# Clipped QKV attention, quantised context product and top-two LoRA feed-forward block

A Trainium2 kernel in raw Bass, and a series of changes to it. Each change is traced through the code, then its result is given.

Every compute engine walks the list `ORDER` of (stage, tile) pairs and runs the stages that it has, over four tiles of 128 rows. The tensor engine projects, transposes and multiplies into two `G`, two `T` and two `SC` PSUM buffers; `bank_uses` gives each use a slot and a running number, which the `*_full` and `*_free` semaphores count. The vector engine does clipping, norms and routing, the scalar engine copies and exponentials, and gpsimd reciprocal roots and context quantisation, with counting semaphores such as `q1_ready` for their products. One SBUF buffer serves as `r1`, `r2`, `r3` and `qd` in stages O, G and I, and `last_read` with `r_free()` records its latest reader for the next writer.

## The inputs

The reference program's inputs, by name, type and shape:

~~~text
x: float32 [2, 256, 512]
ctx_4096: float32 [2, 512, 512]
L0_attn_w_qkv: float32 [1536, 512]
L0_attn_q_ln_w: float32 [512]
L0_attn_q_ln_b: float32 [512]
L0_attn_k_ln_w: float32 [512]
L0_attn_k_ln_b: float32 [512]
L0_attn_w_out: float32 [512, 512]
L0_xattn_x1_scale: float32 [1]
L0_xattn_x1_zp: float32 [1]
L0_xattn_x2_scale: float32 [1]
L0_xattn_x2_zp: float32 [1]
L0_ffn_W_base: float32 [512, 512]
L0_ffn_b_base: float32 [512]
L0_ffn_W_router: float32 [8, 512]
L0_ffn_A: float32 [8, 16, 512]
L0_ffn_B: float32 [8, 512, 16]
~~~

## The kernel

This version passes the check below.

~~~python
import numpy as np
import concourse.bass as bass
from concourse import mybir
from contextlib import ExitStack
P = 128
B, S, D = 2, 256, 512
TILES = B * S // P
QT = S // P
KT = D // P
H = 32
DH = D // H
PARTS = 6
PR = PARTS * DH
AUG = 32
HG = 8
NG = H // HG
VW = 32
E = 8
R = 16
ER = E * R
CTX = 512
CT = CTX // P
CLIP = 8.0
EPS = 1e-5
LORA_SCALE = 2.0
MASKED = -1e30
QMAX = 255.0
CENTRE = 128.0
ROUND = 1.5 * 2.0 ** 23
ORDER = [("A", 0), ("N", 0), ("A", 1), ("B", 0), ("N", 1), ("C", 0), ("A", 2), ("E", 0), ("B", 1), ("N", 2), ("C", 1),
         ("F", 0), ("A", 3), ("O", 0), ("E", 1), ("B", 2), ("N", 3), ("C", 2), ("S", 0), ("G", 0), ("F", 1), ("E", 2),
         ("B", 3), ("C", 3), ("O", 1), ("H", 0), ("G", 1), ("F", 2), ("E", 3), ("I", 0), ("O", 2), ("S", 1), ("H", 1),
         ("G", 2), ("F", 3), ("I", 1), ("O", 3), ("H", 2), ("G", 3), ("I", 2), ("H", 3), ("I", 3)]
def bank_uses(keys, slots):
    return {key: (i % slots, i // slots + 1) for i, key in enumerate(keys)}
def blocks_of(t):
    return [(k, k == t) for k in range(t - t % QT, t + 1)]
def build(nc, xT, xrow, wqkvT, ln, woT, ctx4, scal, wbT, arT, loraB, identf, identb, maskc, kaug, qaug, mcols, iota, out):
    fp32, bf16, u32 = mybir.dt.float32, mybir.dt.bfloat16, mybir.dt.uint32
    ALU = mybir.AluOpType
    ACT = mybir.ActivationFunctionType
    AX = mybir.AxisListType
    ctx = ExitStack()
    with ctx:
        def sb(name, shape, dt=fp32):
            return ctx.enter_context(nc.sbuf_tensor(name, shape, dt))
        def pb(name, shape, dt=fp32):
            return ctx.enter_context(nc.psum_tensor(name, shape, dt))
        def sem(name):
            return ctx.enter_context(nc.semaphore(name))
        xT_s = sb("xT_s", [P, TILES, KT, P])
        x_s = sb("x_s", [P, TILES, D])
        wqkv_s = sb("wqkv_s", [P, 3, KT, D])
        ln_s = sb("ln_s", [P, 5, D])
        wo_s = sb("wo_s", [P, KT, D])
        ctx_s = sb("ctx_s", [P, CT, D])
        q2_s = sb("q2_s", [P, 2, CT, D], bf16)
        wb_s = sb("wb_s", [P, KT, D])
        ar_s = sb("ar_s", [P, KT, E + ER])
        lb_s = sb("lb_s", [ER, D])
        idf = sb("idf", [P, P])
        idb = sb("idb", [P, P], bf16)
        mask_s = sb("mask_s", [P, 2, P], bf16)
        ones_b = sb("ones_b", [P, P], bf16)
        qaug_s = sb("qaug_s", [P, QT, P], bf16)
        iota_s = sb("iota_s", [P, E])
        scal_s = sb("scal_s", [P, 4])
        a12 = sb("a12", [P, 2])
        inv_s = sb("inv_s", [P, 2])
        s12 = sb("s12", [P, 1])
        kaa = sb("kaa", [P, 1])
        halfs = sb("halfs", [P, 2])
        kst = sb("kst", [P, QT, H, P], bf16)
        qst = sb("qst", [P, 2, H, P], bf16)
        vaug = sb("vaug", [P, TILES, H, VW])
        lin = sb("lin", [P, 2, D])
        nrm = sb("nrm", [P, 2, D])
        res = sb("res", [P, 2, D])
        stk = sb("stk", [P, 2, H, PR], bf16)
        st6 = sb("st6", [P, 2, 6])
        mv = sb("mv", [P, 2, 2, 2])
        rs2 = sb("rs2", [P, 2, 2])
        ve2 = sb("ve2", [P, 2])
        mx = sb("mx", [P, H])
        md = sb("md", [P, H])
        mtok = sb("mtok", [P, TILES, NG, AUG], bf16)
        mT = sb("mT", [P, P], bf16)
        PTN = 4
        pt = sb("pt", [P, PTN, HG, P])
        osb = sb("osb", [P, 2, D])
        rsum = sb("rsum", [P, 2, H // 2])
        att = sb("att", [P, D])
        attT = sb("attT", [P, KT, P])
        r1 = r2 = r3 = qd = sb("r1", [P, D])
        x1 = x2 = x3 = x_s
        stl = sb("stl", [P, 3, 6])
        mvl = sb("mvl", [P, 3, 2])
        vel = sb("vel", [P, 3, 1])
        rsl = sb("rsl", [P, 3, 1])
        q1b = sb("q1b", [P, D], bf16)
        junk = sb("junk", [P, D], bf16)
        rsq = sb("rsq", [P, 1])
        arq = sb("arq", [P, 1])
        q1T = sb("q1T", [P, KT, P], bf16)
        colc = sb("colc", [P, 2, D])
        xb = sb("xb", [P, 2, D])
        x2T = sb("x2T", [P, 2, KT, P])
        lg = sb("lg", [P, 2, E + ER])
        top = sb("top", [P, 8])
        idx = sb("idx", [P, 8], u32)
        idxf = sb("idxf", [P, 2])
        dl = sb("dl", [P, 1])
        ex = sb("ex", [P, 1])
        den = sb("den", [P, 1])
        w01 = sb("w01", [P, 2])
        wsel = sb("wsel", [P, 2, E])
        hw = sb("hw", [P, E, R])
        hwT = sb("hwT", [P, P])
        G = [pb(f"G{i}", [P, D]) for i in range(2)]
        T = [pb(f"T{i}", [P, D]) for i in range(2)]
        SC = [pb(f"SC{i}", [P, 2 * D]) for i in range(2)]
        gkeys, tkeys, skeys = [], [], []
        for st, t in ORDER:
            if st == "A":
                gkeys += [("A", t, j) for j in range(3)]
            if st == "B":
                tkeys += [("B", t, j, g) for j in range(2) for g in range(NG)]
            if st == "C":
                skeys += [("C", t, g) for g in range(NG * (1 + t % QT))]
                tkeys += [("M", t)]
            if st == "E":
                tkeys += [("E", t, 0), ("E", t, 1)]
                skeys += [("E", t, g, k) for g in range(NG) for k in range(len(blocks_of(t)))]
            if st == "F":
                tkeys += [("F", t, 0), ("F", t, 1), ("FT", t)]
            if st == "O":
                gkeys += [("O", t)]
            if st == "S":
                gkeys += [("S", t)]
            if st == "G":
                tkeys += [("G", t)]
                gkeys += [("G", t)]
            if st == "H":
                tkeys += [("H", t)]
                gkeys += [("H", t)]
            if st == "I":
                gkeys += [("I", t)]
                tkeys += [("I", t)]
        guse, tuse, suse = bank_uses(gkeys, 2), bank_uses(tkeys, 2), bank_uses(skeys, 2)
        g_full, g_free = [sem(f"g_full{i}") for i in range(2)], [sem(f"g_free{i}") for i in range(2)]
        t_full, t_free = [sem(f"t_full{i}") for i in range(2)], [sem(f"t_free{i}") for i in range(2)]
        s_full, s_free = [sem(f"s_full{i}") for i in range(2)], [sem(f"s_free{i}") for i in range(2)]
        ld_x = [sem(f"ld_x{t}") for t in range(TILES)]
        ld_w = [sem(f"ld_w{j}") for j in range(3)]
        names = ("ln id mask kaug qaug mcols xrow wo ctx scal wb ar lb iota").split()
        ld = {n: sem("ld_" + n) for n in names}
        prod = ("const_ready lin_ready v_ready st_ready mv_ready ve_ready rstd_ready n1_ready n2_ready c1_ready r_ready c2_ready "
                "c3_ready stack_ready vones qaug_ready max_ready m1 m2 m3 m4 mT_ready maug_ready exp_ready pv_done "
                "o_ready rsum_ready att_ready attT_ready r1_ready stl_ready mvl_ready vel_ready rsl_ready x1_ready "
                "qd1 qd2 qd3 q1_ready rowsum_ready arq_ready q1T_ready col_ready t1_ready r2_ready x2_ready "
                "xb_ready x2T_ready lg_ready top_ready idx_ready idxf_ready dl_ready ex_ready den_ready w_ready w0_ready w1_ready "
                "ws0 ws1 wsel_ready hw_ready hwT_ready r3_ready x3_ready out_done inv_ready q2a q2b q2_ready sc1 sc2 "
                "qk_transposed wt_done lbias").split()
        s = {n: sem(n) for n in prod}
        block = ctx.enter_context(nc.Block())
        @block.sync
        def _(sp):
            def load(dst, src, signal):
                sp.dma_start(dst, src).then_inc(signal, 16)
            load(xT_s[:, 0, :, :], xT[0], ld_x[0])
            load(scal_s[:, :], scal, ld["scal"])
            for j in range(3):
                load(wqkv_s[:, j, :, :], wqkvT[j], ld_w[j])
            load(ln_s[:, :, :], ln, ld["ln"])
            load(idf[:, :], identf, ld["id"])
            load(idb[:, :], identb, ld["id"])
            load(mask_s[:, :, :], maskc, ld["mask"])
            load(qaug_s[P - AUG:P, :, :], qaug, ld["qaug"])
            load(xT_s[:, 1, :, :], xT[1], ld_x[1])
            load(kst[P - AUG:P, :, :, :], kaug, ld["kaug"])
            for t in range(TILES):
                load(mtok[:, t, :, :], mcols[t % QT], ld["mcols"])
            for t in range(2, TILES):
                load(xT_s[:, t, :, :], xT[t], ld_x[t])
            load(iota_s[:, :], iota, ld["iota"])
            load(x_s[:, :, :], xrow, ld["xrow"])
            load(wo_s[:, :, :], woT, ld["wo"])
            load(ctx_s[:, :, :], ctx4[0], ld["ctx"])
            load(ar_s[:, :, :], arT, ld["ar"])
            load(wb_s[:, :, :], wbT, ld["wb"])
            load(lb_s[:, :], loraB, ld["lb"])
            sp.wait_ge(s["q2_ready"], CT)
            load(ctx_s[:, :, :], ctx4[1], ld["ctx"])
            for t in range(TILES):
                sp.wait_ge(s["x3_ready"], t + 1)
                sp.dma_start(out[t], x3[:, t, :]).then_inc(s["out_done"], 16)
            sp.wait_ge(s["out_done"], 16 * TILES)
        nblk, grp_of, n, m = {}, [], 0, 0
        exp_tiles = [t for st, t in ORDER if st == "E"]
        for t in exp_tiles:
            for g in range(NG):
                for k in range(len(blocks_of(t))):
                    nblk[t, g, k] = n
                    grp_of.append(m)
                    n += 1
                m += 1
        def scores_done(eng, t):
            for g in range(NG - 2, NG):
                for k in range(len(blocks_of(t))):
                    eng.wait_ge(s_full[suse["E", t, g, k][0]], suse["E", t, g, k][1])
        @block.tensor
        def _(pe):
            def begin(full, free, use):
                slot, n = use
                if n > 1:
                    pe.wait_ge(free[slot], n - 1)
                return slot
            def done(free, use):
                pe.wait_ge(free[use[0]], use[1])
            def project(bank, lhs, rhs, kts, stop=True):
                for kt in range(kts):
                    last = nc.tensor.matmul(bank, lhs[:, kt, :], rhs[:, kt, :], start=kt == 0, stop=stop and kt == kts - 1)
                return last
            def stage_a(t):
                pe.wait_ge(ld_x[t], 16)
                for j in range(3):
                    if t == 0:
                        pe.wait_ge(ld_w[j], 16)
                    i = begin(g_full, g_free, guse["A", t, j])
                    project(G[i][:, :], xT_s[:, t, :, :], wqkv_s[:, j, :, :], KT).then_inc(g_full[i], 1)
            def stage_b(t):
                if t == 0:
                    pe.wait_ge(ld["id"], 32)
                for j in range(2):
                    pe.wait_ge(s["c3_ready"], 2 * t + j + 1)
                    for g in range(NG):
                        i = begin(t_full, t_free, tuse["B", t, j, g])
                        tb = T[i][:, :].bitcast(bf16)
                        for c in range(HG):
                            last = nc.tensor.transpose(tb[0:PR, c * P:(c + 1) * P], stk[:, j, g * HG + c, :], idb[:, :])
                        last.then_inc(t_full[i], 1)
            def stage_c(t):
                qt = t % QT
                per = HG // (1 + qt)
                if t == 0:
                    pe.wait_ge(ld["mask"], 16)
                    pe.wait_ge(ld["kaug"], 16)
                pe.wait_ge(s["qaug_ready"], t + 1)
                for j in range(2):
                    for g in range(NG):
                        done(t_free, tuse["B", t, j, g])
                for u in range(H // per):
                    i = begin(s_full, s_free, suse["C", t, u])
                    for bank in range(2):
                        cols = SC[i][:, bank * D:(bank + 1) * D].rearrange("p (h k) -> p h k", k=P * (1 + qt))
                        hb = per // 2
                        nc.tensor.matmul(cols[:, :, qt * P:(qt + 1) * P], idb[:, :],
                                         mask_s[:, 0:1, :].broadcast_to([P, hb, P]), start=True, stop=False,
                                         skip_group_check=True)
                        for c in range(hb):
                            h = u * per + bank * hb + c
                            last = nc.tensor.matmul(cols[:, c, :].rearrange("p (a k) -> p a k", k=P), qst[:, t % 2, h, :], kst[:, 0:qt + 1, h, :],
                                                    start=False, stop=c == hb - 1, skip_group_check=True)
                    last.then_inc(s_full[i], 1)
                pe.wait_ge(s["m4"], t + 1)
                i = begin(t_full, t_free, tuse["M", t])
                nc.tensor.transpose(T[i][:, :].bitcast(bf16)[:, 0:P], mtok[:, t, :, :].rearrange("p g c -> p (g c)"),
                                    idb[:, :]).then_inc(t_full[i], 1)
            def stage_e(t):
                pe.wait_ge(s["maug_ready"], t + 1)
                done(g_free, guse["A", t, 2])
                pe.wait_ge(s["const_ready"], 1)
                blks = blocks_of(t)
                def scores(g):
                    for k, (kt, diagonal) in enumerate(blks):
                        i = begin(s_full, s_free, suse["E", t, g, k])
                        for bank in range(2):
                            cols = SC[i][:, bank * D:(bank + 1) * D].rearrange("p (h q) -> p h q", q=P)
                            if diagonal:
                                nc.tensor.matmul(cols[:, :, :], idb[:, :],
                                                 mask_s[:, 1:2, :].broadcast_to([P, HG // 2, P]), start=True,
                                                 stop=False, skip_group_check=True)
                            for c in range(HG // 2):
                                h = g * HG + bank * (HG // 2) + c
                                last = nc.tensor.matmul(cols[:, c, :], kst[:, kt % QT, h, :], qst[:, t % 2, h, :],
                                                        start=not diagonal, stop=(not diagonal) or c == HG // 2 - 1,
                                                        skip_group_check=True)
                        last.then_inc(s_full[i], 1)
                def values(g):
                    if g % 2 == 0:
                        begin(t_full, t_free, tuse["E", t, g // 2])
                    i = tuse["E", t, g // 2][0]
                    for k in range(len(blks)):
                        done(s_free, suse["E", t, g, k])
                    for quad in range(2):
                        for k, (kt, _) in enumerate(blks):
                            for c in range(4):
                                col = (g % 2) * 2 + quad
                                last = nc.tensor.matmul(T[i][VW * c:VW * (c + 1), col * P:(col + 1) * P],
                                                        vaug[:, kt, g * HG + quad * 4 + c, :],
                                                        pt[:, nblk[t, g, k] % PTN, quad * 4 + c, :],
                                                        start=k == 0, stop=k == len(blks) - 1, skip_group_check=True)
                    last.then_inc(s["pv_done"] if g % 2 == 0 else t_full[i], 1)
                scores(0)
                for g in range(NG):
                    if g + 1 < NG:
                        scores(g + 1)
                    values(g)
            def stage_f(t):
                for half in range(2):
                    done(t_free, tuse["E", t, half])
                    i = begin(t_full, t_free, tuse["F", t, half])
                    for c in range(4):
                        last = nc.tensor.transpose(T[i][:, c * P:(c + 1) * P], osb[:, half, c * P:(c + 1) * P], idf[:, :])
                    last.then_inc(t_full[i], 1)
                for half in range(2):
                    done(t_free, tuse["F", t, half])
                i = begin(t_full, t_free, tuse["FT", t])
                for c in range(KT):
                    last = nc.tensor.transpose(T[i][:, c * P:(c + 1) * P], att[:, c * P:(c + 1) * P], idf[:, :])
                last.then_inc(t_full[i], 1)
            def stage_o(t):
                if t == 0:
                    pe.wait_ge(ld["wo"], 16)
                done(t_free, tuse["FT", t])
                i = begin(g_full, g_free, guse["O", t])
                project(G[i][:, :], attT, wo_s, KT).then_inc(g_full[i], 1)
            def stage_s(b):
                pe.wait_ge(s["q2_ready"], CT * (b + 1))
                pe.wait_ge(s["const_ready"], 1)
                i = begin(g_full, g_free, guse["S", b])
                for kt in range(CT):
                    last = nc.tensor.matmul(G[i][:, :], ones_b[:, :], q2_s[:, b, kt, :], start=kt == 0, stop=kt == CT - 1)
                last.then_inc(g_full[i], 1)
            def stage_g(t):
                pe.wait_ge(s["q1_ready"], t + 1)
                i = begin(t_full, t_free, tuse["G", t])
                for c in range(KT):
                    last = nc.tensor.transpose(T[i][:, :].bitcast(bf16)[:, c * P:(c + 1) * P], q1b[:, c * P:(c + 1) * P], idb[:, :])
                last.then_inc(t_full[i], 1)
                done(t_free, tuse["G", t])
                i = begin(g_full, g_free, guse["G", t])
                project(G[i][:, :], q1T, q2_s[:, t // QT, :, :], CT).then_inc(g_full[i], 1)
            def stage_h(t):
                pe.wait_ge(s["x2_ready"], t + 1)
                i = begin(t_full, t_free, tuse["H", t])
                for c in range(KT):
                    last = nc.tensor.transpose(T[i][:, c * P:(c + 1) * P], x2[:, t, c * P:(c + 1) * P], idf[:, :])
                last.then_inc(t_full[i], 1)
                if t == 0:
                    pe.wait_ge(ld["ar"], 16)
                done(t_free, tuse["H", t])
                i = begin(g_full, g_free, guse["H", t])
                project(G[i][:, 0:E + ER], x2T[:, t % 2, :, :], ar_s, KT).then_inc(g_full[i], 1)
            def stage_i(t):
                if t == 0:
                    pe.wait_ge(ld["wb"], 16)
                    pe.wait_ge(ld["lb"], 16)
                i = begin(g_full, g_free, guse["I", t])
                project(G[i][:, :], x2T[:, t % 2, :, :], wb_s, KT, stop=False)
                pe.wait_ge(s["hw_ready"], t + 1)
                j = begin(t_full, t_free, tuse["I", t])
                nc.tensor.transpose(T[j][:, 0:P], hw[:, :, :].rearrange("p e r -> p (e r)"), idf[:, :]).then_inc(t_full[j], 1)
                done(t_free, tuse["I", t])
                nc.tensor.matmul(G[i][:, :], hwT[:, :], lb_s[:, :], start=False, stop=True).then_inc(g_full[i], 1)
            stages = {"A": stage_a, "B": stage_b, "C": stage_c, "E": stage_e, "F": stage_f, "O": stage_o, "S": stage_s,
                      "G": stage_g, "H": stage_h, "I": stage_i}
            for st, t in ORDER:
                if st in stages:
                    stages[st](t)
        @block.vector
        def _(dve):
            def full(sems, use):
                dve.wait_ge(sems[use[0]], use[1])
                return use[0]
            def tile_stats(n, src):
                nc.vector.bn_stats(stl[:, n, :], src).then_inc(s["stl_ready"], 1)
                count["stl"] += 1
                dve.wait_ge(s["stl_ready"], count["stl"])
                nc.vector.bn_aggr(mvl[:, n, :], stl[:, n, :]).then_inc(s["mvl_ready"], 1)
            def normalise(n, dst, src, signal):
                count["rsl"] += 1
                dve.wait_ge(s["rsl_ready"], count["rsl"])
                nc.vector.tensor_scalar(dst, src, mvl[:, n, 0:1], rsl[:, n, 0:1], ALU.subtract, ALU.mult).then_inc(signal, 1)
            count = {"stl": 0, "rsl": 0}
            last_read = []
            def r_free():
                if last_read:
                    dve.wait_ge(*last_read[-1])
            def stage_a(t):
                if t == 0:
                    dve.wait_ge(ld["scal"], 16)
                    nc.vector.reciprocal(inv_s[:, :], scal_s[:, :].rearrange("p (a c) -> p a c", c=2)[:, :, 0]).then_inc(s["inv_ready"], 1)
                    dve.wait_ge(s["inv_ready"], 1)
                    nc.vector.memset(ones_b[:, :], 1.0)
                    nc.vector.memset(halfs[:, :], -0.5)
                    nc.vector.memset(vaug[:, :, :, DH:VW], 0.0).then_inc(s["vones"], 1)
                    dve.wait_ge(s["vones"], 1)
                    nc.vector.memset(vaug[:, :, :, DH:DH + 1], 1.0).then_inc(s["const_ready"], 1)
                sl = t % 2
                for j in range(2):
                    i = full(g_full, guse["A", t, j])
                    if t >= 1:
                        dve.wait_ge(s["n1_ready"], 2 * (t - 1) + j + 1)
                    nc.vector.tensor_scalar(lin[:, j, :], G[i][:, :], -CLIP, CLIP, ALU.max, ALU.min).then_inc(g_free[i], 1)
                    dve.wait_ge(g_free[i], guse["A", t, j][1])
                    nc.vector.bn_stats(st6[:, j, :], lin[:, j, :]).then_inc(s["st_ready"], 1)
                    dve.wait_ge(s["st_ready"], 2 * t + j + 1)
                    if t >= 2:
                        dve.wait_ge(s["n2_ready"], 2 * (t - 2) + j + 1)
                    nc.vector.bn_aggr(mv[:, sl, j, :], st6[:, j, :]).then_inc(s["mv_ready"], 1)
                i = full(g_full, guse["A", t, 2])
                nc.vector.tensor_scalar(vaug[:, t, :, 0:DH], G[i][:, :].rearrange("p (h d) -> p h d", d=DH),
                                        -CLIP, CLIP, ALU.max, ALU.min).then_inc(g_free[i], 1)
            def stage_n(t):
                sl = t % 2
                for j in range(2):
                    if t >= 1:
                        dve.wait_ge(s["c1_ready"], 2 * (t - 1) + j + 1)
                    dve.wait_ge(s["mv_ready"], 2 * t + j + 1)
                    if t == 0:
                        dve.wait_ge(s["lbias"], 1)
                    nc.vector.scalar_tensor_tensor(nrm[:, j, :], lin[:, j, :], mv[:, sl, j, 0:1], ln_s[:, 2 * j, :],
                                                   ALU.subtract, ALU.mult).then_inc(s["n1_ready"], 1)
                for j in range(2):
                    dve.wait_ge(s["n1_ready"], 2 * t + j + 1)
                    dve.wait_ge(s["rstd_ready"], 2 * t + j + 1)
                    nc.vector.scalar_tensor_tensor(nrm[:, j, :], nrm[:, j, :], rs2[:, sl, j:j + 1], ln_s[:, 2 * j + 1, :],
                                                   ALU.mult, ALU.add).then_inc(s["n2_ready"], 1)
                for j in range(2):
                    c1at, c2at, c3at = (2, 0, 1) if j == 0 else (0, 3, 4)
                    v = nrm[:, j, :].rearrange("p (h d) -> p h d", d=DH)
                    r = res[:, j, :].rearrange("p (h d) -> p h d", d=DH)
                    dve.wait_ge(s["c1_ready"], 2 * t + j + 1)
                    nc.vector.tensor_tensor(r, v, stk[:, j, :, c1at * DH:(c1at + 1) * DH], ALU.subtract).then_inc(s["r_ready"], 1)
                for j in range(2):
                    c1at, c2at, c3at = (2, 0, 1) if j == 0 else (0, 3, 4)
                    r = res[:, j, :].rearrange("p (h d) -> p h d", d=DH)
                    dve.wait_ge(s["c2_ready"], 2 * t + j + 1)
                    nc.vector.tensor_tensor(stk[:, j, :, c3at * DH:(c3at + 1) * DH], r,
                                            stk[:, j, :, c2at * DH:(c2at + 1) * DH], ALU.subtract).then_inc(s["c3_ready"], 1)
            def stage_b(t):
                if t >= 2:
                    scores_done(dve, t - 2)
                for g in range(NG):
                    i = full(t_full, tuse["B", t, 1, g])
                    nc.vector.tensor_copy(qst[0:PR, t % 2, g * HG:(g + 1) * HG, :],
                                          T[i][:, :].bitcast(bf16)[0:PR, :].rearrange("p (h q) -> p h q", q=P)).then_inc(t_free[i], 1)
            def stage_c(t):
                qt = t % QT
                per = HG // (1 + qt)
                for u in range(H // per):
                    i = full(s_full, suse["C", t, u])
                    nc.vector.tensor_reduce(mx[:, u * per:(u + 1) * per],
                                            SC[i][:, :].rearrange("p (h k) -> p h k", h=per), AX.X, ALU.max).then_inc(s_free[i], 1)
                dve.wait_ge(s_free[i], suse["C", t, u][1])
                dve.wait_ge(s_free[1 - i], suse["C", t, u - 1][1])
                if t == 0:
                    dve.wait_ge(ld["mcols"], 16 * TILES)
                m_v = mx[:, :].rearrange("p (g c) -> p g c", c=HG)
                d_v = md[:, :].rearrange("p (g c) -> p g c", c=HG)
                nc.vector.tensor_scalar(mtok[:, t, :, 0:HG], m_v, -1.0, None, ALU.mult).then_inc(s["m1"], 1)
                dve.wait_ge(s["m1"], t + 1)
                nc.vector.scalar_tensor_tensor(d_v, m_v, -1.0, mtok[:, t, :, 0:HG], ALU.mult, ALU.subtract).then_inc(s["m2"], 1)
                dve.wait_ge(s["m2"], t + 1)
                nc.vector.tensor_copy(mtok[:, t, :, HG:2 * HG], d_v).then_inc(s["m3"], 1)
                dve.wait_ge(s["m3"], t + 1)
                nc.vector.tensor_tensor(mtok[:, t, :, 2 * HG:3 * HG], d_v, mtok[:, t, :, HG:2 * HG], ALU.subtract).then_inc(s["m4"], 1)
                i = full(t_full, tuse["M", t])
                nc.vector.tensor_copy(mT[:, :], T[i][:, :].bitcast(bf16)[:, 0:P]).then_inc(t_free[i], 1)
                dve.wait_ge(t_free[i], tuse["M", t][1])
                for g in range(NG):
                    last = nc.vector.tensor_copy(qst[P - AUG:P, t % 2, g * HG:(g + 1) * HG, :],
                                                 mT[AUG * g:AUG * (g + 1), :].unsqueeze(1).broadcast_to([AUG, HG, P]))
                last.then_inc(s["maug_ready"], 1)
            def stage_e(t):
                for half in range(2):
                    i = full(t_full, tuse["E", t, half])
                    if t >= 1:
                        dve.wait_ge(t_full[tuse["F", t - 1, half][0]], tuse["F", t - 1, half][1])
                    nc.vector.tensor_copy(osb[:, half, :], T[i][:, :]).then_inc(t_free[i], 1)
            def stage_f(t):
                for half in range(2):
                    i = full(t_full, tuse["F", t, half])
                    o = T[i][:, :].rearrange("p (h c) -> p h c", c=VW)
                    nc.vector.reciprocal(rsum[:, half, :], o[:, :, DH]).then_inc(s["rsum_ready"], 1)
                    dve.wait_ge(s["rsum_ready"], 2 * t + half + 1)
                    if t >= 1:
                        dve.wait_ge(t_full[tuse["FT", t - 1][0]], tuse["FT", t - 1][1])
                    nc.vector.tensor_tensor(att[:, half * 256:(half + 1) * 256].rearrange("p (h d) -> p h d", d=DH),
                                            o[:, :, 0:DH], rsum[:, half, :].unsqueeze(2).broadcast_to([P, H // 2, DH]),
                                            ALU.mult).then_inc(t_free[i], 1)
            def stage_o(t):
                i = full(g_full, guse["O", t])
                if t == 0:
                    dve.wait_ge(ld["xrow"], 16)
                r_free()
                nc.vector.tensor_tensor(r1[:, :], G[i][:, :], x_s[:, t, :], ALU.add).then_inc(g_free[i], 1)
                dve.wait_ge(g_free[i], guse["O", t][1])
                tile_stats(0, r1[:, :])
                normalise(0, x1[:, t, :], r1[:, :], s["x1_ready"])
                dve.wait_ge(s["x1_ready"], t + 1)
                nc.vector.tensor_scalar(qd[:, :], x1[:, t, :], inv_s[:, 0:1], scal_s[:, 1:2], ALU.mult, ALU.add).then_inc(s["qd1"], 1)
                dve.wait_ge(s["qd1"], t + 1)
                nc.vector.tensor_scalar(qd[:, :], qd[:, :], QMAX, ROUND, ALU.min, ALU.add).then_inc(s["qd2"], 1)
                dve.wait_ge(s["qd2"], t + 1)
                if t >= 1:
                    dve.wait_ge(s["rowsum_ready"], t)
                    dve.wait_ge(t_full[tuse["G", t - 1][0]], tuse["G", t - 1][1])
                nc.vector.tensor_scalar(q1b[:, :], qd[:, :], ROUND, -(ROUND + CENTRE), ALU.max, ALU.add).then_inc(s["q1_ready"], 1)
                last_read.append((s["q1_ready"], t + 1))
            def stage_s(b):
                if b == 0:
                    z = scal_s[:, :].rearrange("p (a c) -> p a c", c=2)
                    nc.vector.tensor_scalar(a12[:, :], z[:, :, 1], -1.0, CENTRE, ALU.mult, ALU.add).then_inc(s["sc1"], 1)
                    nc.vector.tensor_tensor(s12[:, :], scal_s[:, 0:1], scal_s[:, 2:3], ALU.mult).then_inc(s["sc1"], 1)
                    dve.wait_ge(s["sc1"], 2)
                    nc.vector.tensor_scalar(kaa[:, :], a12[:, 0:1], a12[:, 1:2], float(CTX), ALU.mult, ALU.mult).then_inc(s["sc2"], 1)
                    dve.wait_ge(s["sc2"], 1)
                i = full(g_full, guse["S", b])
                nc.vector.tensor_scalar(colc[:, b, :], G[i][:, :], a12[:, 0:1], kaa[:, :], ALU.mult, ALU.add).then_inc(g_free[i], 1)
            def stage_g(t):
                b = t // QT
                dve.wait_ge(s["rowsum_ready"], t + 1)
                nc.vector.tensor_tensor(arq[:, :], rsq[:, :], a12[:, 1:2], ALU.mult).then_inc(s["arq_ready"], 1)
                dve.wait_ge(s["arq_ready"], t + 1)
                i = full(g_full, guse["G", t])
                dve.wait_ge(g_free[guse["S", b][0]], guse["S", b][1])
                r_free()
                nc.vector.scalar_tensor_tensor(r2[:, :], G[i][:, :], arq[:, :], colc[:, b, :], ALU.add, ALU.add).then_inc(g_free[i], 1)
                dve.wait_ge(g_free[i], guse["G", t][1])
                nc.vector.scalar_tensor_tensor(r2[:, :], r2[:, :], s12[:, :], x1[:, t, :], ALU.mult, ALU.add).then_inc(s["r2_ready"], 1)
                dve.wait_ge(s["r2_ready"], t + 1)
                tile_stats(1, r2[:, :])
                normalise(1, x2[:, t, :], r2[:, :], s["x2_ready"])
                last_read.append((s["x2_ready"], t + 1))
            def stage_h(t):
                i = full(g_full, guse["H", t])
                sl = t % 2
                nc.vector.tensor_copy(lg[:, sl, :], G[i][:, 0:E + ER]).then_inc(g_free[i], 1)
                dve.wait_ge(g_free[i], guse["H", t][1])
                nc.vector.max(top[:, :], lg[:, sl, 0:E]).then_inc(s["top_ready"], 1)
                dve.wait_ge(s["top_ready"], t + 1)
                if t >= 1:
                    dve.wait_ge(s["ex_ready"], t)
                nc.vector.tensor_tensor(dl[:, :], top[:, 1:2], top[:, 0:1], ALU.subtract).then_inc(s["dl_ready"], 1)
                nc.vector.max_index(idx[:, :], top[:, :], lg[:, sl, 0:E]).then_inc(s["idx_ready"], 1)
                dve.wait_ge(s["idx_ready"], t + 1)
                nc.vector.tensor_copy(idxf[:, :], idx[:, 0:2]).then_inc(s["idxf_ready"], 1)
                dve.wait_ge(s["ex_ready"], t + 1)
                nc.vector.tensor_scalar(den[:, :], ex[:, :], 1.0, 1.0 / LORA_SCALE, ALU.add, ALU.mult).then_inc(s["den_ready"], 1)
                dve.wait_ge(s["den_ready"], t + 1)
                nc.vector.reciprocal(w01[:, 0:1], den[:, :]).then_inc(s["w0_ready"], 1)
                dve.wait_ge(s["w0_ready"], t + 1)
                nc.vector.tensor_tensor(w01[:, 1:2], w01[:, 0:1], ex[:, :], ALU.mult).then_inc(s["w1_ready"], 1)
                dve.wait_ge(s["w1_ready"], t + 1)
                dve.wait_ge(s["idxf_ready"], t + 1)
                for j in range(2):
                    nc.vector.tensor_scalar(wsel[:, j, :], iota_s[:, :], idxf[:, j:j + 1], w01[:, j:j + 1],
                                            ALU.is_equal, ALU.mult).then_inc(s["ws0"], 1)
                dve.wait_ge(s["ws0"], 2 * t + 2)
                nc.vector.tensor_tensor(wsel[:, 0, :], wsel[:, 0, :], wsel[:, 1, :], ALU.add).then_inc(s["wsel_ready"], 1)
                dve.wait_ge(s["wsel_ready"], t + 1)
                if t >= 1:
                    dve.wait_ge(t_full[tuse["I", t - 1][0]], tuse["I", t - 1][1])
                nc.vector.tensor_tensor(hw[:, :, :], lg[:, sl, E:E + ER].rearrange("p (e r) -> p e r", r=R),
                                        wsel[:, 0, :].unsqueeze(2).broadcast_to([P, E, R]), ALU.mult).then_inc(s["hw_ready"], 1)
            def stage_i(t):
                i = full(g_full, guse["I", t])
                dve.wait_ge(s["xb_ready"], t + 1)
                r_free()
                nc.vector.tensor_tensor(r3[:, :], G[i][:, :], xb[:, t % 2, :], ALU.add).then_inc(g_free[i], 1)
                dve.wait_ge(g_free[i], guse["I", t][1])
                tile_stats(2, r3[:, :])
                normalise(2, x3[:, t, :], r3[:, :], s["x3_ready"])
                last_read.append((s["x3_ready"], t + 1))
            stages = {"A": stage_a, "N": stage_n, "B": stage_b, "C": stage_c, "E": stage_e, "F": stage_f, "O": stage_o,
                      "S": stage_s, "G": stage_g, "H": stage_h, "I": stage_i}
            for st, t in ORDER:
                stages[st](t)
        @block.scalar
        def _(act):
            def values_done(m):
                t, g = exp_tiles[m // NG], m % NG
                if g % 2 == 0:
                    act.wait_ge(s["pv_done"], m // 2 + 1)
                else:
                    full(t_full, tuse["E", t, g // 2])
            def full(sems, use):
                act.wait_ge(sems[use[0]], use[1])
                return use[0]
            def stage_n(t):
                for j in range(2):
                    act.wait_ge(s["n2_ready"], 2 * t + j + 1)
                    if t >= 1:
                        use = tuse["B", t - 1, j, NG - 1]
                        act.wait_ge(t_full[use[0]], use[1])
                        use = tuse["B", t - 1, j, NG - 2]
                        act.wait_ge(t_full[use[0]], use[1])
                    at = 2 if j == 0 else 0
                    nc.scalar.activation(
                        stk[:, j, :, at * DH:(at + 3) * DH].rearrange("p h (a d) -> p h a d", d=DH),
                        nrm[:, j, :].rearrange("p (h d) -> p h d", d=DH).unsqueeze(2).broadcast_to([P, H, 3, DH]),
                        ACT.Copy).then_inc(s["c1_ready"], 1)
                for j in range(2):
                    act.wait_ge(s["r_ready"], 2 * t + j + 1)
                    at, step = (0, 5) if j == 0 else (3, 2)
                    parts = stk[:, j, :, :].rearrange("p h (a d) -> p h a d", d=DH)
                    nc.scalar.activation(
                        parts[:, :, at:at + step + 1:step, :],
                        res[:, j, :].rearrange("p (h d) -> p h d", d=DH).unsqueeze(2).broadcast_to([P, H, 2, DH]),
                        ACT.Copy).then_inc(s["c2_ready"], 1)
            def stage_b(t):
                if t >= QT:
                    scores_done(act, t - t % QT - 1)
                for g in range(NG):
                    i = full(t_full, tuse["B", t, 0, g])
                    nc.scalar.activation(kst[0:PR, t % QT, g * HG:(g + 1) * HG, :],
                                         T[i][:, :].bitcast(bf16)[0:PR, :].rearrange("p (h q) -> p h q", q=P),
                                         ACT.Copy).then_inc(t_free[i], 1)
            def stage_e(t):
                for g in range(NG):
                    for k in range(len(blocks_of(t))):
                        i = full(s_full, suse["E", t, g, k])
                        n = nblk[t, g, k]
                        if n >= PTN:
                            values_done(grp_of[n - PTN])
                        nc.scalar.activation(pt[:, n % PTN, :, :].rearrange("p h q -> p (h q)"), SC[i][:, :], ACT.Exp).then_inc(s_free[i], 1)
            def stage_f(t):
                i = full(t_full, tuse["FT", t])
                if t >= 1:
                    use = guse["O", t - 1]
                    act.wait_ge(g_full[use[0]], use[1])
                nc.scalar.activation(attT[:, :, :].rearrange("p a b -> p (a b)"), T[i][:, :], ACT.Copy).then_inc(t_free[i], 1)
            def stage_g(t):
                i = full(t_full, tuse["G", t])
                if t >= 1:
                    use = guse["G", t - 1]
                    act.wait_ge(g_full[use[0]], use[1])
                nc.scalar.activation(q1T[:, :, :].rearrange("p a b -> p (a b)"), T[i][:, :].bitcast(bf16)[:, 0:D], ACT.Copy).then_inc(t_free[i], 1)
                if t >= 1:
                    act.wait_ge(s["arq_ready"], t)
                nc.scalar.activation(junk[:, :], q1b[:, :], ACT.Copy, accum_out=rsq[:, :]).then_inc(s["rowsum_ready"], 1)
            def stage_h(t):
                i = full(t_full, tuse["H", t])
                nc.scalar.activation(x2T[:, t % 2, :, :].rearrange("p a b -> p (a b)"), T[i][:, :], ACT.Copy).then_inc(t_free[i], 1)
                act.wait_ge(s["dl_ready"], t + 1)
                if t >= 1:
                    act.wait_ge(s["w1_ready"], t)
                nc.scalar.activation(ex[:, :], dl[:, :], ACT.Exp).then_inc(s["ex_ready"], 1)
            def stage_i(t):
                i = full(t_full, tuse["I", t])
                if t >= 1:
                    use = guse["I", t - 1]
                    act.wait_ge(g_full[use[0]], use[1])
                nc.scalar.activation(hwT[:, :], T[i][:, 0:P], ACT.Copy).then_inc(t_free[i], 1)
            stages = {"N": stage_n, "B": stage_b, "E": stage_e, "F": stage_f, "G": stage_g, "H": stage_h, "I": stage_i}
            for st, t in ORDER:
                if st in stages:
                    stages[st](t)
        @block.gpsimd
        def _(pool):
            scale = DH ** -0.5
            def rstd(dst, tmp, var, n, ready, mid):
                nc.gpsimd.tensor_scalar(tmp, var, EPS, None, ALU.add).then_inc(s[mid], 1)
                count[mid] += 1
                pool.wait_ge(s[mid], count[mid])
                nc.gpsimd.tensor_tensor(dst, tmp, halfs[:, 0:n], ALU.pow).then_inc(s[ready], 1)
                count[ready] += 1
            count = {"ve_ready": 0, "rstd_ready": 0, "vel_ready": 0, "rsl_ready": 0}
            def stage_a(t):
                sl = t % 2
                if t == 0:
                    pool.wait_ge(ld["qaug"], 16)
                    pool.wait_ge(ld["ln"], 16)
                    nc.gpsimd.tensor_scalar(ln_s[:, 2:4, :], ln_s[:, 2:4, :], scale, None, ALU.mult).then_inc(s["lbias"], 1)
                    pool.wait_ge(s["lbias"], 1)
                    pool.wait_ge(s["const_ready"], 1)
                for j in range(2):
                    pool.wait_ge(s["mv_ready"], 2 * t + j + 1)
                    rstd(rs2[:, sl, j:j + 1], ve2[:, j:j + 1], mv[:, sl, j, 1:2], 1, "rstd_ready", "ve_ready")
            def stage_b(t):
                if t >= 2:
                    scores_done(pool, t - 2)
                for signal in ("rstd_ready", "rsl_ready", "q2_ready", "xb_ready"):
                    if count.get(signal, 0) > 0:
                        pool.wait_ge(s[signal], count[signal])
                nc.gpsimd.tensor_scalar(qst[P - AUG:P, t % 2, :, :],
                                        qaug_s[P - AUG:P, t % QT, :].unsqueeze(1).broadcast_to([AUG, H, P]),
                                        1.0, None, ALU.mult).then_inc(s["qaug_ready"], 1)
                pool.wait_ge(s["qaug_ready"], t + 1)
            def stage_o(t):
                ln_rstd(0)
            def ln_rstd(n):
                count["mvl"] = count.get("mvl", 0) + 1
                pool.wait_ge(s["mvl_ready"], count["mvl"])
                rstd(rsl[:, n, :], vel[:, n, :], mvl[:, n, 1:2], 1, "rsl_ready", "vel_ready")
            def stage_g(t):
                ln_rstd(1)
                pool.wait_ge(s["x2_ready"], t + 1)
                if t >= 2:
                    pool.wait_ge(g_free[guse["I", t - 2][0]], guse["I", t - 2][1])
                nc.gpsimd.tensor_tensor(xb[:, t % 2, :], x2[:, t, :], ln_s[:, 4, :], ALU.add).then_inc(s["xb_ready"], 1)
                count["xb_ready"] = t + 1
            def stage_i(t):
                ln_rstd(2)
            def quantise_context(c):
                b, kt = c // CT, c % CT
                if kt == 0:
                    pool.wait_ge(ld["ctx"], 16 * (b + 1))
                    pool.wait_ge(s["inv_ready"], 1)
                v = ctx_s[:, kt, :]
                nc.gpsimd.tensor_scalar(v, v, inv_s[:, 1:2], scal_s[:, 3:4], ALU.mult, ALU.add).then_inc(s["q2a"], 1)
                pool.wait_ge(s["q2a"], c + 1)
                nc.gpsimd.tensor_scalar(v, v, QMAX, ROUND, ALU.min, ALU.add).then_inc(s["q2b"], 1)
                pool.wait_ge(s["q2b"], c + 1)
                nc.gpsimd.tensor_scalar(q2_s[:, b, kt, :], v, ROUND, -(ROUND + CENTRE), ALU.max, ALU.add).then_inc(s["q2_ready"], 1)
                count["q2_ready"] = c + 1
            stages = {"A": stage_a, "B": stage_b, "O": stage_o, "G": stage_g, "I": stage_i}
            for st, t in ORDER:
                if st in stages:
                    stages[st](t)
                if (st, t) in (("A", 2), ("A", 3)):
                    for c in range(CT):
                        quantise_context((t - 2) * CT + c)
def three_parts(a):
    from ml_dtypes import bfloat16
    a = a.astype(np.float64)
    hi = a.astype(np.float32).astype(bfloat16)
    mid = (a - hi.astype(np.float64)).astype(np.float32).astype(bfloat16)
    lo = (a - hi.astype(np.float64) - mid.astype(np.float64)).astype(np.float32).astype(bfloat16)
    return hi, mid, lo
def constants():
    from ml_dtypes import bfloat16
    ident = np.eye(P, dtype=np.float32)
    i = np.arange(P)
    mask = np.where(i[:, None] >= i[None, :], 0.0, MASKED).astype(np.float32)
    masks = np.stack([mask, mask.T], axis=1).astype(bfloat16)
    slopes = (1.0 / np.power(np.float32(2.0), np.arange(1, H + 1, dtype=np.float32) * np.float32(8.0 / H))).astype(np.float32)
    pos = np.arange(S)
    kaug = np.zeros((AUG, QT, H, P), dtype=bfloat16)
    rise = three_parts(slopes[:, None].astype(np.float64) * pos[None, :])
    fall = three_parts(-slopes)
    for h in range(H):
        for part in range(3):
            kaug[part * HG + h % HG, :, h, :] = 1.0
            kaug[3 * HG + part, :, h, :] = rise[part][h].reshape(QT, P)
            kaug[3 * HG + 3 + part, :, h, :] = fall[part][h]
    qaug = np.zeros((AUG, QT, P), dtype=bfloat16)
    qaug[3 * HG:3 * HG + 3] = 1.0
    qaug[3 * HG + 3:3 * HG + 6] = pos.reshape(QT, P)[None]
    mcols = np.zeros((QT, P, H // HG, AUG), dtype=bfloat16)
    mcols[:] = np.transpose(qaug, (1, 2, 0))[:, :, None, :]
    iota = np.broadcast_to(np.arange(E, dtype=np.float32), (P, E)).copy()
    return ident, ident.astype(bfloat16), masks, kaug, qaug, mcols, iota
def kernel(**inputs):
    import concourse.bacc as _bacc
    from concourse.bass_utils import run_bass_kernel_spmd as _run
    f = {k: np.asarray(v) for k, v in inputs.items()}
    def rows(w, n):
        return np.ascontiguousarray(w.reshape(-1, P, n).transpose(1, 0, 2))
    x = f["x"].reshape(B * S, D)
    xT = np.ascontiguousarray(x.reshape(TILES, P, KT, P).transpose(0, 3, 2, 1))
    xrow = np.ascontiguousarray(x.reshape(TILES, P, D).transpose(1, 0, 2))
    wq, wk, wv = f["L0_attn_w_qkv"].reshape(3, D, D)
    wqkvT = np.stack([rows(w.T, D) for w in (wk, wq, wv)])
    ln = np.stack([f["L0_attn_k_ln_w"], f["L0_attn_k_ln_b"], f["L0_attn_q_ln_w"], f["L0_attn_q_ln_b"], f["L0_ffn_b_base"]])
    ln = np.ascontiguousarray(np.broadcast_to(ln, (P, 5, D)))
    woT = rows(f["L0_attn_w_out"].T, D)
    ctx4 = np.stack([rows(f["ctx_4096"][b], D) for b in range(B)])
    scal = np.concatenate([f["L0_xattn_x1_scale"], f["L0_xattn_x1_zp"], f["L0_xattn_x2_scale"], f["L0_xattn_x2_zp"]])
    scal = np.ascontiguousarray(np.broadcast_to(scal, (P, 4)))
    wbT = rows(f["L0_ffn_W_base"].T, D)
    arT = rows(np.concatenate([f["L0_ffn_W_router"], f["L0_ffn_A"].reshape(ER, D)]).T, E + ER)
    loraB = np.ascontiguousarray(f["L0_ffn_B"].transpose(0, 2, 1).reshape(ER, D))
    ident, identb, masks, kaug, qaug, mcols, iota = constants()
    nc = _bacc.Bacc("TRN2", target_bir_lowering=False, num_devices=1)
    arrays, args = {}, []
    for name, a in dict(xT=xT, xrow=xrow, wqkvT=wqkvT, ln=ln, woT=woT, ctx4=ctx4, scal=scal, wbT=wbT, arT=arT, loraB=loraB,
                        identf=ident, identb=identb, maskc=masks, kaug=kaug, qaug=qaug, mcols=mcols, iota=iota).items():
        a = np.ascontiguousarray(a)
        arrays[name + "_dram"] = a
        args.append(nc.dram_tensor(name + "_dram", a.shape, mybir.dt.from_np(a.dtype), kind="ExternalInput").ap())
    out = nc.dram_tensor("out_dram", (TILES, P, D), mybir.dt.float32, kind="ExternalOutput").ap()
    build(nc, *args, out)
    r = _run(nc, [arrays], core_ids=[0])
    return r.results[0]["out_dram"].reshape(B, S, D)
~~~

## The check

Each version is built for the chip and then run in the instruction-level simulator with its race detector on. The run must end, and the outputs must be finite and agree with the reference within bounds. A version can fail by a data race (a PSUM bank conflict among them), a semaphore race, a deadlock, NaN or inf, wrong values, a read of memory that it has not written, or a refusal by the build. The simulator fills memory that was never written with NaN and refuses most reads of bytes that still belong to an earlier tile.

## Change 1, to the kernel above

~~~diff
--- before.py
+++ after.py
@@ -508,7 +508,6 @@
                     dve.wait_ge(s["rowsum_ready"], t)
                     dve.wait_ge(t_full[tuse["G", t - 1][0]], tuse["G", t - 1][1])
                 nc.vector.tensor_scalar(q1b[:, :], qd[:, :], ROUND, -(ROUND + CENTRE), ALU.max, ALU.add).then_inc(s["q1_ready"], 1)
-                last_read.append((s["q1_ready"], t + 1))
             def stage_s(b):
                 if b == 0:
                     z = scal_s[:, :].rearrange("p (a c) -> p a c", c=2)
@@ -526,7 +525,6 @@
                 dve.wait_ge(s["arq_ready"], t + 1)
                 i = full(g_full, guse["G", t])
                 dve.wait_ge(g_free[guse["S", b][0]], guse["S", b][1])
-                r_free()
                 nc.vector.scalar_tensor_tensor(r2[:, :], G[i][:, :], arq[:, :], colc[:, b, :], ALU.add, ALU.add).then_inc(g_free[i], 1)
                 dve.wait_ge(g_free[i], guse["G", t][1])
                 nc.vector.scalar_tensor_tensor(r2[:, :], r2[:, :], s12[:, :], x1[:, t, :], ALU.mult, ALU.add).then_inc(s["r2_ready"], 1)
~~~

The change deletes the `last_read` entry that `stage_o` appends for `q1_ready` and the `r_free()` call before the first write of `r2` in the vector engine's `stage_g`. Two things are to be checked: whether the waits left in `stage_g` order the `r2` write after the `q1b` instruction's read of `qd`, and whether `last_read[-1]` names the buffer's latest reader at each `r_free()` in `stage_o` and `stage_i`.

In the vector engine's `stage_g(t)`, `dve.wait_ge(s["rowsum_ready"], t + 1)` stands before the first `r2` write. The scalar engine raises that count with its `junk` activation, after `full(t_full, tuse["G", t])`. The tensor engine raises `t_full` with the transposes of `q1b`, which follow `pe.wait_ge(s["q1_ready"], t + 1)`. `q1_ready` gets one increment per tile, attached to the `q1b` instruction; the Trainium skill's page "PSUM — Partial Sum Buffer" states that engine-attached updates fire on completion. The read of `qd` has therefore ended before `r2` is written.

`ORDER` runs the buffer's users as O0, G0, O1, G1, I0, O2, G2, I1, O3, G3, I2, I3. Between an O and the next `r_free()` stands that tile's G, which appends its own entry. At O1, O2 and O3 the list ends in `x2_ready` 1, `x3_ready` 1 and `x3_ready` 2; at I0 to I3 in `x2_ready` 2, 3, 4 and `x3_ready` 3. Each is the `normalise` that read the buffer last, and O0 is the first writer.

Verdict: it passes the check.

Result: the version passed the check.

## Change 2, to the kernel above

~~~diff
--- before.py
+++ after.py
@@ -508,7 +508,6 @@
                     dve.wait_ge(s["rowsum_ready"], t)
                     dve.wait_ge(t_full[tuse["G", t - 1][0]], tuse["G", t - 1][1])
                 nc.vector.tensor_scalar(q1b[:, :], qd[:, :], ROUND, -(ROUND + CENTRE), ALU.max, ALU.add).then_inc(s["q1_ready"], 1)
-                last_read.append((s["q1_ready"], t + 1))
             def stage_s(b):
                 if b == 0:
                     z = scal_s[:, :].rearrange("p (a c) -> p a c", c=2)
~~~

The change deletes the line in the vector engine's `stage_o` that appends `q1_ready` to `last_read`, and keeps every `r_free()` call. Two things are to be checked: whether `last_read[-1]` names the shared buffer's latest reader at the `r_free()` calls in `stage_o` and `stage_i`, and whether the `r2` write in `stage_g` is ordered after the `q1b` instruction's read of `qd`.

With the line gone, only `stage_g` and `stage_i` append, each for the `normalise` that reads the buffer last in its stage. The users come as O0, G0, O1, G1, I0, O2, G2, I1, O3, G3, I2, I3. O0 finds an empty list and nothing to protect. O1 follows G0 and awaits `x2_ready` 1; O2 and O3 follow I0 and I1 and await `x3_ready` 1 and 2. I0, I1 and I2 follow G1, G2 and G3 and await `x2_ready` 2, 3 and 4; I3 awaits `x3_ready` 3. Each names the latest reader.

In `stage_g` the list ends in nothing at G0, and in `x2_ready` 1, `x3_ready` 1 and `x3_ready` 2 at G1 to G3, all older than the `q1b` instruction. Another line orders that read: `dve.wait_ge(s["rowsum_ready"], t + 1)`. At G0 the scalar engine's increment follows `t_full[0]` at 18, raised by the tensor engine's transposes, and those follow `pe.wait_ge(s["q1_ready"], t + 1)`. The later tiles pass through the same three lines, so `qd` has been read before `r2` is written.

Verdict: it passes the check.

Result: the version passed the check.

## Change 3, to the kernel above

~~~diff
--- before.py
+++ after.py
@@ -475,10 +475,13 @@
                 last.then_inc(s["maug_ready"], 1)
             def stage_e(t):
                 for half in range(2):
-                    i = full(t_full, tuse["E", t, half])
+                    i = full_after_pv(t, half)
                     if t >= 1:
                         dve.wait_ge(t_full[tuse["F", t - 1, half][0]], tuse["F", t - 1, half][1])
                     nc.vector.tensor_copy(osb[:, half, :], T[i][:, :]).then_inc(t_free[i], 1)
+            def full_after_pv(t, half):
+                dve.wait_ge(s["pv_done"], NG * t + 2 * half + 2)
+                return tuse["E", t, half][0]
             def stage_f(t):
                 for half in range(2):
                     i = full(t_full, tuse["F", t, half])
@@ -494,7 +497,6 @@
                 i = full(g_full, guse["O", t])
                 if t == 0:
                     dve.wait_ge(ld["xrow"], 16)
-                r_free()
                 nc.vector.tensor_tensor(r1[:, :], G[i][:, :], x_s[:, t, :], ALU.add).then_inc(g_free[i], 1)
                 dve.wait_ge(g_free[i], guse["O", t][1])
                 tile_stats(0, r1[:, :])
~~~

The change makes the vector engine's `stage_e` wait on `pv_done` through a new `full_after_pv` instead of on `t_full`, and deletes `r_free()` from `stage_o`. Two things are to be checked: whether each `r1` write in `stage_o` is ordered after the shared buffer's previous reader, and whether `pv_done` can reach `NG * t + 2 * half + 2` at each wait with the increments that `values` makes.

I0 and O2 are neighbours in `ORDER`, and I0 ends with `normalise(2, x3[:, t, :], r3[:, :], s["x3_ready"])`, which reads the shared buffer. Without `r_free()`, O2 writes `r1` after `full(g_full, guse["O", t])`; the tensor engine's part awaits the `FT` release and `g_free[1]` at 9, which G1 gives. Neither covers `x3_ready`, so the write is unordered after the read. E0 stands earlier in `ORDER`, so its wait is met first.

`values` raises `pv_done` only where `g % 2 == 0`, so E0 supplies two increments. The vector engine's half 0 awaits 2 and passes; half 1 awaits 4. The third increment belongs to E1.

The tensor engine has B1 before E1. There `("B", 1, 0, 1)` is use 7 of `T[0]`, and `begin` awaits `t_free[0]` at 6. The sixth release belongs to `("E", 0, 1)`, the `osb` copy of half 1, which is behind the wait for 4. The copy needs E1, E1 needs B1, and B1 needs the copy: a deadlock.

Verdict: it deadlocks.

Result: the version deadlocked.

~~~text
DeadlockException: Deadlock detected!
simulate(): machine quiescent with 52 timeline(s) still parked — deadlock:
  core 0 I-1570: parked on SemWait { wait: SyncWait { sync_type: semaphore, id: 157, ant_name: Some("pv_done"), wait_mode: sem_ge_imm, wait_value: Some(4), wait_reg: None }, receive_overhead_ns: 7 }
  core 0 I-1572: parked on DeviceAcquire { device: Engine { engine: DVE, component: WAIT_STAGE }, role: OTHER, parts: DeviceParts { mask: 65535, mode: 0 } }
  core 0 I-1574: parked on DeviceAcquire { device: Engine { engine: DVE, component: WAIT_STAGE }, role: OTHER, parts: DeviceParts { mask: 65535, mode: 0 } }
  core 0 I-1576: parked on DeviceAcquire { device: Engine { engine: DVE, component: WAIT_STAGE }, role: OTHER, parts: DeviceParts { mask: 65535, mode: 0 } }
[cut]
~~~
